# A change to a kernel

A Trainium2 kernel in raw Bass. Each change is traced through the code before it is run; then its result is given, and at the end why.

## The inputs

From the reference program:

~~~python
kernel_name = 'mk_adaln_d1_jaxref_r8_1b6c1e'
~~~

The reference program's inputs, by name, type and shape:

~~~text
L0_attn_hidden_states: float32 [2, 1024, 128]
L0_attn_W_in: float32 [512, 128]
L0_attn_W_x: float32 [40, 256]
L0_attn_W_dt: float32 [256, 8]
L0_attn_b_dt: float32 [256]
L0_attn_A_log: float32 [256, 16]
L0_attn_W_bc: float32 [32, 256]
L0_attn_W_zy: float32 [256, 256]
L0_attn_W_mix: float32 [256, 256]
L0_attn_D: float32 [256]
L0_attn_ln_gamma: float32 [256]
L0_attn_ln_beta: float32 [256]
L0_attn_W_out: float32 [128, 256]
L0_ffn_Ws1: float32 [128, 512]
L0_ffn_bs1: float32 [512]
L0_ffn_Ws2: float32 [256, 128]
L0_ffn_bs2: float32 [128]
L0_ffn_We1: float32 [12, 128, 768]
L0_ffn_be1: float32 [12, 768]
L0_ffn_We2: float32 [12, 384, 128]
L0_ffn_be2: float32 [12, 128]
L0_ffn_Wr: float32 [128, 12]
L0_ffn_br: float32 [12]
L0_c: float32 [2, 128]
L0_wmod: float32 [128, 768]
~~~

## The kernel

This version passes the check below. Parts that the changes do not touch are left out, as marked.

~~~python
import concourse.bass as bass
from concourse import mybir
from concourse.alu_op_type import AluOpType as ALU
from contextlib import ExitStack
import numpy as np
F32 = mybir.dt.float32
U32 = mybir.dt.uint32
ACT = mybir.ActivationFunctionType
AX = mybir.AxisListType
NB, L, DM = 2, 1024, 128
DI, NS, RK = 256, 16, 8
T = 256
NC = L // T
NT = T // 128
NTT = NB * NT
EV = 9
STEP = 0.99
EPS = 1e-5
NTILE = DI * NS // 128
NG = 8
UC = EV * NB
XW = DI + 2 * NS
NE, HR, HS = 12, 384, 256
TAU = 1.5
TOK = NB * T
def log1p_coefficients(degree):
    k = np.arange(degree + 1)
    at = 0.5 + 0.5 * np.cos(np.pi * (k + 0.5) / (degree + 1))
    fit = np.polynomial.chebyshev.Chebyshev.fit(at, np.log1p(at) / at, degree, domain=[0, 1])
    return [float(x) for x in fit.convert(kind=np.polynomial.polynomial.Polynomial).coef]
def adaln_block_kernel(nc, hidden, WinT, WxT, Wdt9, AlogS, WbcT, WzyT, WmixT, chanT, WoutT,
                       Ws1, bs1T, Ws2, bs2T, We1, be1T, We2, be2, Wr, br, cT, wmod, consts, out):
    ctx = ExitStack()
    with ctx:
        def sb(name, shape, dt=F32):
            return ctx.enter_context(nc.sbuf_tensor(name, shape, dt))
        def ps(name, shape):
            return ctx.enter_context(nc.psum_tensor(name, shape, F32))
        def sem(name):
            return ctx.enter_context(nc.semaphore(name))
        ident = sb("ident", [128, 128])
# ... lines 42 to 46 left out
        imix = sb("imix", [128, 2, DI])
        wbc = sb("wbc", [128, 2, 2 * NS])
# ... lines 49 to 65 left out
        X = sb("X", [128, NTT, DM])
# ... lines 67 to 70 left out
        delta = sb("delta", [128, NTT, DI])
        xm = sb("xm", [128, NTT, XW])
        decay = sb("decay", [128, NTILE, NB, T])
        yT = sb("yT", [128, NB, 2, T + 1])
# ... lines 75 to 77 left out
        xD = sb("xD", [128, NB, NT, DI])
        bcs = sb("bcs", [128, NT, 2, NS])
        sq = sb("sq", [128, NT, 2, NS])
        ss = sb("ss", [128, NT, 2])
        sdb = sb("sdb", [128, NT, 2])
        rn = sb("rn", [128, NT, 2])
        Bn = sb("Bn", [128, NT, NS])
        U = sb("U", [128, 4, NT, 8, 128])
        cexp = sb("cexp", [128, NT, NS, 32])
        crep = sb("crep", [128, NB, 4, T])
        hring = sb("hring", [128, 4, 4, T])
        gring = sb("gring", [128, 4, 4, T])
        yTs = sb("yTs", [128, 2, T])
        st = sb("st", [128, NTT, 6])
        mv = sb("mv", [128, NTT, 2])
        sd = sb("sd", [128, NTT])
# ... lines 94 to 98 left out
        yps = ps("yps", [128, 2, 512])
        mm = ps("mm", [128, 2, 512])
# ... lines 101 to 107 left out
        dt_exp = sem("dt_exp"); dt_relu = sem("dt_relu"); poly = sem("poly"); delta_ok = sem("delta_ok")
        drep_p = sem("drep_p"); drep_a = sem("drep_a"); dbank = sem("dbank"); decay_ok = sem("decay_ok")
        y_zero = sem("y_zero")
        mix_mm = sem("mix_mm"); bc_ok = sem("bc_ok"); m_step = sem("m_step"); bc_sd = sem("bc_sd")
        rn_ok = sem("rn_ok"); v_ok = sem("v_ok"); bn_ok = sem("bn_ok"); xd_ok = sem("xd_ok")
        cexp_ok = sem("cexp_ok"); crep_mm = sem("crep_mm"); crep_ok = sem("crep_ok")
        quarter = sem("quarter"); u_ok = sem("u_ok"); scanned = sem("scanned"); carried = sem("carried")
# ... lines 115 to 127 left out
        def alone(eng):
            eng.nop(nofuse=True)
# ... lines 130 to 143 left out
        NW = 14 + 2 + 2 + 2
        def geg(e):
            return hflat[:, (e % 2) * 1536:(e % 2) * 1536 + 1536].rearrange("p (k t) -> p k t", k=3)
        def actw(e):
            return gflat[:, (e % 2) * 1536:(e % 2) * 1536 + 1536].rearrange("p (k t) -> p k t", k=3)
# ... lines 149 to 161 left out
        def abank(n):
            return ups[:, n % 3, :]
        def gbank(n):
            return (ups[:, 3, :], yps[:, 0, :], yps[:, 1, :])[n % 3]
# ... lines 166 to 168 left out
            def load(dst, src, s=w_in):
                sp.dma_start(dst, src).then_inc(s, 16)
# ... lines 171 to 211 left out
        NFW = 3 + 2 * NE + 2
        @block.gpsimd
        def _(pool):
# ... lines 215 to 218 left out
            def multiply(u, b, first=False):
                for g in range(NG):
                    q = g // 2
                    if g == 0:
                        pool.wait_ge(crep_ok, u * 2 + 2)
                    pool.wait_ge(scanned, u * 16 + 2 * g + 2)
                    if not (first and g < 4):
                        pool.wait_ge(summed, u * 8 + g - 3)
                    nc.gpsimd.tensor_tensor(
                        gring[:, g % 4, :, :], hring[:, g % 4, :, :],
                        crep[:, b, q:q + 1, :].to_broadcast([128, 4, T]), ALU.mult).then_inc(g_ok, 1)
            with pool.Fori(0, NC) as c:
                pool.wait_ge(x_mid, c + 1)
                alone(pool)
                nc.gpsimd.memset(yT[:, :, :, :], 0.0).then_inc(y_zero, 1)
                pool.wait_ge(delta_ok, c + 1)
                alone(pool)
# ... lines 236 to 258 left out
        def _(act):
            A = nc.scalar.activation
            act.wait_ge(w_in, 16 * NW)
            A(silc[:, :], silc[:, :], ACT.Silu).then_inc(silu_c, 1)
            A(Aneg[:, :], Aneg[:, :], ACT.Exp).then_inc(a_exp, 1)
            def form(vu, b, first=False):
                act.wait_ge(bc_ok, vu + 1)
                A(sdb[:, :, :], ss[:, :, :], ACT.Sqrt).then_inc(bc_sd, 1)
                act.wait_ge(rn_ok, vu + 1)
                if first:
                    pass
                for tt in range(NT):
                    A(cexp[:, tt, :, :], bcs[:, tt, 1, :].rearrange("p (n o) -> p n o", o=1).to_broadcast([128, NS, 32]),
                      ACT.Copy, scale=rn[:, tt, 1:2]).then_inc(cexp_ok, 1)
                act.wait_ge(bn_ok, vu + 1)
                act.wait_ge(v_ok, vu + 1)
                for q in range(4):
                    if not first:
                        act.wait_ge(u_ok, vu * 16 + 4 * q - 12)
                    for n in range(4):
                        for tt in range(NT):
                            last = A(U[:, q, tt, :, 32 * n:32 * n + 32],
                                     v[:, b, tt, :].rearrange("p (k d) -> p k d", k=8),
                                     ACT.Copy, scale=Bn[:, tt, 4 * q + n:4 * q + n + 1])
                    last.then_inc(quarter, 1)
                    if q == 1:
                        act.wait_ge(crep_mm, vu + 1)
                        for k in range(2):
                            A(crep[:, b, 2 * k:2 * k + 2, :].rearrange("p q t -> p (q t)"), mm[:, k, :],
                              ACT.Copy).then_inc(crep_ok, 1)
            def normalise(w, b, last=False):
                for blk in range(2):
                    act.wait_ge(summed, w * 8 + 7 + blk)
                    A(yTs[:, blk, :], yps[:, blk, 0:T], ACT.Copy).then_inc(y_ev, 1)
                act.wait_ge(l_agg, w * 2 + 2)
                A(sd[:, 0:NT], mv[:, 0:NT, 1], ACT.Sqrt, bias=EPS).then_inc(l_sd, 1)
                act.wait_ge(n_T, w + 1)
                for blk in range(2):
                    src = mm[:, 1, blk * T:(blk + 1) * T]
                    if last:
                        A(yT[:, b, blk, 1:T + 1], src, ACT.Identity, bias=chan[:, blk, 1:2],
                          scale=chan[:, blk, 0:1]).then_inc(gy_ok, 1)
                    else:
                        A(gy[:, blk, :], src, ACT.Identity, bias=damp[:, blk, 1:2],
                          scale=damp[:, blk, 0:1]).then_inc(gy_ok, 1)
            with act.Fori(0, NC) as c:
                act.wait_ge(ln1_agg, c * NTT + NTT)
                A(sd[:, :], mv[:, :, 1], ACT.Sqrt, bias=EPS).then_inc(ln1_sd, 1)
                for k in range(2):
                    act.wait_ge(x_mm, c * 2 + k + 1)
                    A(xT[:, k, :], ups[:, k, :], ACT.Copy).then_inc(x_T, 1)
                act.wait_ge(setup_pool, 1)
                act.wait_ge(dl_mm, c + 1)
                A(dlow[0:RK, :], mm[0:RK, 1, :], ACT.Copy).then_inc(dl_sb, 1)
                act.wait_ge(dt_mm, c + 1)
                A(dabs, ups[:, 2:4, :].rearrange("p k t -> p (k t)"), ACT.Abs).then_inc(dt_abs, 1)
                act.wait_ge(dt_abs, c + 1)
                A(dexp_, dabs, ACT.Exp, scale=-1.0).then_inc(dt_exp, 1)
                A(drelu, ups[:, 2:4, :].rearrange("p k t -> p (k t)"), ACT.Relu).then_inc(dt_relu, 1)
                act.wait_ge(xm_mm, c + 1)
                A(xm[:, 0:2, :], mm[:, :, 0:XW], ACT.Copy).then_inc(xm_sb, 1)
                A(xm[:, 2:4, :], yps[:, :, 0:XW], ACT.Copy).then_inc(xm_sb, 1)
                act.wait_ge(delta_ok, c + 1)
                for k in range(2, 4):
                    A(drep[:, k, :, :, :],
                      delta[:, k, :].rearrange("p (k o d) -> p k o d", k=8, o=1).to_broadcast([128, 8, 4, 32]),
                      ACT.Copy).then_inc(drep_a, 1)
                act.wait_ge(a_neg, 1)
                for k in range(8):
# ... lines 328 to 331 left out
                                 scale=Aneg[:, tile:tile + 1])
                    last.then_inc(decay_ok, 1)
                form(c * UC, 0, first=True)
                form(c * UC + 1, 1)
                with act.Fori(0, EV - 1) as i:
                    u = c * UC + i * 2
                    normalise(u, 0)
                    form(u + 2, 0)
                    normalise(u + 1, 1)
                    form(u + 3, 1)
                normalise(c * UC + UC - 2, 0, last=True)
                normalise(c * UC + UC - 1, 1, last=True)
                for m in range(2):
                    act.wait_ge(z_mm, c * 2 + m + 1)
                    A(sT[:, m, :], ups[:, m, :], ACT.Silu).then_inc(z_silu, 1)
            act.wait_ge(fw_in, 16 * NFW)
            with act.Fori(0, NC) as c:
                act.wait_ge(f_agg, c * NTT + NTT)
                A(sd[:, :], mv[:, :, 1], ACT.Sqrt, bias=EPS).then_inc(f_sd, 1)
                act.wait_ge(r_dif, c + 1)
                A(er, dif, ACT.Exp).then_inc(r_e, 1)
                act.wait_ge(w_T, c + 1)
                A(wTs, mm[0:NE, 1, :], ACT.Copy).then_inc(w_Ts, 1)
                for e in range(NE + 1):
                    if e < NE:
                        act.wait_ge(wb_mm, c * NE + e + 1)
                        if e >= 2:
                            act.wait_ge(act_ok, c * NE + e - 1)
                        A(wbs[:, e % 2, :], mm[:, 1, :], ACT.Copy).then_inc(wb_sb, 1)
                    for k in range(3 if e < NE else 2):
                        n = 3 * e + k
# ... lines 363 to 365 left out
                        bias = be1s[:, e, 3 + k:4 + k] if e < NE else bs1s[:, 2 + k:3 + k]
                        A(gel[:, k, :], gbank(n), ACT.Gelu, bias=bias).then_inc(gelu, 1)
        @block.vector
        def _(dve):
            V = nc.vector
            dve.wait_ge(w_in, 16 * NW)
            V.tensor_scalar(imix[:, :, :], wxm[:, :, 0:DI], -1.0, None, ALU.mult).then_inc(setup_dve, 1)
            dve.wait_ge(setup_dve, 1)
            for k in range(2):
                V.tensor_tensor(imix[:, k, 128 * k:128 * k + 128], imix[:, k, 128 * k:128 * k + 128], ident[:, :],
                                ALU.add).then_inc(setup_dve, 1)
            V.tensor_scalar(damp[:, :, :], chan[:, :, :], STEP, None, ALU.mult).then_inc(setup_dve, 1)
            dve.sem_inc(x_mid, 1)
            dve.sem_inc(x_out, 1)
            dve.wait_ge(a_exp, 1)
            V.tensor_scalar(Aneg[:, :], Aneg[:, :], -1.0, None, ALU.mult).then_inc(a_neg, 1)
            dve.wait_ge(mod_mm, 1)
            V.tensor_copy(modT[:, :, :].rearrange("p k b -> p (k b)"), mm[:, 0, 0:6 * NB]).then_inc(mod_sb, 1)
            dve.wait_ge(mod_sb, 1)
            sgn, mag = modsg[:, 0, :], modsg[:, 1, :]
            flatm = modT[:, :, :].rearrange("p k b -> p (k b)")
            V.tensor_scalar(sgn, flatm, 0.0, 2.0, ALU.is_ge, ALU.mult).then_inc(gates, 1)
            V.tensor_scalar(mag, flatm, -1.0, None, ALU.mult).then_inc(gates, 1)
            dve.wait_ge(gates, 2)
            V.tensor_scalar(sgn, sgn, -1.0, None, ALU.add).then_inc(gates, 1)
            V.tensor_tensor(mag, mag, flatm, ALU.max).then_inc(gates, 1)
            dve.wait_ge(gates, 4)
            V.tensor_scalar(mag, mag, 0.25, None, ALU.max).then_inc(gates, 1)
            dve.wait_ge(gates, 5)
            V.tensor_tensor(mag, mag, sgn, ALU.mult).then_inc(gates, 1)
            dve.wait_ge(gates, 6)
            for k in (2, 5):
                V.tensor_copy(modT[:, k, :], mag[:, NB * k:NB * k + NB]).then_inc(gates, 1)
            for k in (1, 4):
                V.tensor_scalar(modT[:, k, :], modT[:, k, :], 1.0, None, ALU.add).then_inc(gates, 1)
            dve.wait_ge(gates, 10)
            def mixed(vu, b):
                row = slice(b * NT, (b + 1) * NT)
                dve.wait_ge(mix_mm, vu + 1)
                V.tensor_copy(bcs[:, :, :, :].rearrange("p t k n -> p t (k n)"), mm[:, :, DI:XW]).then_inc(m_step, 1)
                dve.wait_ge(m_step, vu * 3 + 1)
                V.tensor_tensor(sq[:, :, :, :], bcs[:, :, :, :], bcs[:, :, :, :], ALU.mult).then_inc(m_step, 1)
                dve.wait_ge(m_step, vu * 3 + 2)
                V.tensor_reduce(ss[:, :, :], sq[:, :, :, :], AX.X, ALU.add).then_inc(m_step, 1)
                dve.wait_ge(m_step, vu * 3 + 3)
                V.tensor_scalar(ss[:, :, :], ss[:, :, :], EPS * EPS, None, ALU.max).then_inc(bc_ok, 1)
                V.tensor_tensor(v[:, b, :, :], mm[:, :, 0:DI], delta[:, row, :], ALU.mult).then_inc(v_ok, 1)
                dve.wait_ge(bc_sd, vu + 1)
                V.reciprocal(rn[:, :, :], sdb[:, :, :]).then_inc(rn_ok, 1)
                dve.wait_ge(rn_ok, vu + 1)
                V.tensor_tensor(Bn[:, :, :], bcs[:, :, 0, :], rn[:, :, 0:1].to_broadcast([128, NT, NS]),
                                ALU.mult).then_inc(bn_ok, 1)
                V.tensor_tensor(xD[:, b, :, :], mm[:, :, 0:DI],
                                Dbc[:, :].rearrange("p (o d) -> p o d", o=1).to_broadcast([128, NT, DI]),
                                ALU.mult).then_inc(xd_ok, 1)
            def layer_norm(w, b):
                dve.wait_ge(y_t, w + 1)
                for tt in range(NT):
                    V.bn_stats(st[:, tt, :], mm[:, 0, tt * DI:(tt + 1) * DI]).then_inc(l_stat, 1)
                for tt in range(NT):
                    dve.wait_ge(l_stat, w * 2 + 1 + tt)
                    alone(dve)
                    V.bn_aggr(mv[:, tt, :], st[:, tt, :]).then_inc(l_agg, 1)
                dve.wait_ge(l_sd, w + 1)
                V.reciprocal(rs[:, 0:NT], sd[:, 0:NT]).then_inc(l_rs, 1)
                dve.wait_ge(l_rs, w + 1)
                for tt in range(NT):
                    V.tensor_scalar(nrm[:, tt, :], mm[:, 0, tt * DI:(tt + 1) * DI], mv[:, tt, 0:1], rs[:, tt:tt + 1],
                                    ALU.subtract, ALU.mult).then_inc(l_n, 1)
            def update(w, b, i, last=False):
                V.tensor_scalar(yT[:, b, :, 0], ylast[:, i + 1, b, :] if last else ylast[:, bass.ds(i + 1, 1), b, :].rearrange("p o k -> p (o k)"), 1.0, None, ALU.mult).then_inc(y_head, 1)
                dve.wait_ge(gy_ok, w * 2 + 2)
                if last:
                    dve.wait_ge(y_head, w + 1)
                    V.tensor_scalar(ylast[:, i + 1, b, :], yT[:, b, :, T], 1.0, None, ALU.mult).then_inc(y_tail, 1)
                else:
                    V.scalar_tensor_tensor(yT[:, b, :, 1:T + 1], yT[:, b, :, 1:T + 1], 1.0 - STEP, gy[:, :, :],
                                           ALU.mult, ALU.add).then_inc(y_new, 1)
            def keep(w, b, i, nth):
                dve.wait_ge(y_new, nth)
                V.tensor_scalar(ylast[:, bass.ds(i + 1, 1), b, :].rearrange("p o k -> p (o k)"), yT[:, b, :, T], 1.0, None, ALU.mult).then_inc(y_tail, 1)
            def scans(u, b, i, static, first=False, after=None):
                def car(t0, t1):
                    if static:
                        return hcar[:, i, b, t0:t1]
                    return hcar[:, bass.ds(i, 1), b, t0:t1].rearrange("p o k -> p (o k)")
                def carry(g):
                    dve.wait_ge(scanned, u * 16 + 2 * g + 2)
                    V.tensor_scalar(car(4 * g, 4 * g + 4), hring[:, g % 4, :, T - 1], 1.0, None, ALU.mult).then_inc(carried, 1)
                for g in range(NG):
                    for k in range(2):
                        dve.wait_ge(u_ok, u * 16 + 2 * g + k + 1)
                        if k == 0 and not (first and g < 4):
                            dve.wait_ge(g_ok, u * 8 + g - 3)
                        for j in (2 * k, 2 * k + 1):
                            tile = 4 * g + j
                            last = V.tensor_tensor_scan(
                                hring[:, g % 4, j, :], decay[:, tile, b, :],
                                ups[:, (2 * g + k) % 4, (j % 2) * T:(j % 2 + 1) * T],
                                car(tile, tile + 1), ALU.mult, ALU.add)
                        last.then_inc(scanned, 1)
                    if g >= 1:
                        carry(g - 1)
                    if after and g in after:
                        after[g]()
                carry(NG - 1)
            with dve.Fori(0, NC) as c:
                dve.wait_ge(x_in, c * 32 + 32)
                for k in range(NTT):
                    V.bn_stats(st[:, k, :], X[:, k, :]).then_inc(ln1_stat, 1)
                for k in range(NTT):
                    dve.wait_ge(ln1_stat, c * NTT + k + 1)
                    alone(dve)
                    V.bn_aggr(mv[:, k, :], st[:, k, :]).then_inc(ln1_agg, 1)
                dve.wait_ge(ln1_sd, c + 1)
                V.reciprocal(rs[:, :], sd[:, :]).then_inc(ln1_rs, 1)
                dve.wait_ge(ln1_rs, c + 1)
                for k in range(NTT):
# ... lines 484 to 490 left out
                dve.wait_ge(dt_exp, c + 1)
                V.tensor_scalar(dpoly, dexp_, coef[-1], None, ALU.mult).then_inc(poly, 1)
                for k, a in enumerate(coef[-2::-1]):
                    dve.wait_ge(poly, c * 10 + k + 1)
                    V.scalar_tensor_tensor(dpoly, dpoly, a, dexp_, ALU.add, ALU.mult).then_inc(poly, 1)
                dve.wait_ge(poly, c * 10 + 10)
                dve.wait_ge(dt_relu, c + 1)
                V.tensor_tensor(delta[:, :, :].rearrange("p k d -> p (k d)"), dpoly, drelu, ALU.add).then_inc(delta_ok, 1)
                dve.wait_ge(decay_ok, c * 8 + 8)
                mixed(c * UC, 0)
                scans(c * UC, 0, 0, True, first=True, after={5: lambda: mixed(c * UC + 1, 1)})
                with dve.Fori(0, EV - 1) as i:
                    u = c * UC + i * 2
                    n = c * (UC - 2) + i * 2
                    def upd(w, b, nth):
                        def go():
                            update(w, b, i)
                            keep(w, b, i, nth)
                        return go
                    scans(u + 1, 1, i, False, after={2: lambda: layer_norm(u, 0), 4: upd(u, 0, n + 1),
                                                     5: lambda: mixed(u + 2, 0)})
                    scans(u + 2, 0, i + 1, False, after={2: lambda: layer_norm(u + 1, 1), 4: upd(u + 1, 1, n + 2),
                                                         5: lambda: mixed(u + 3, 1)})
                w = c * UC + UC - 2
                scans(w + 1, 1, EV - 1, True, after={2: lambda: layer_norm(w, 0),
                                                     4: lambda: update(w, 0, EV - 1, last=True)})
                layer_norm(w + 1, 1)
                update(w + 1, 1, EV - 1, last=True)
                dve.wait_ge(z_silu, c * 2 + 2)
                V.tensor_tensor(sT[:, :, :].rearrange("p k (b t) -> p k b t", b=NB),
                                sT[:, :, :].rearrange("p k (b t) -> p k b t", b=NB),
                                yT[:, :, :, 1:T + 1].rearrange("p b k t -> p k b t"), ALU.mult).then_inc(s_ok, 1)
                dve.wait_ge(o_mm, c + 1)
                for b in range(NB):
                    V.tensor_scalar(xT[:, 0, b * T:(b + 1) * T], ups[:, 2, b * T:(b + 1) * T], modT[:, 2, b:b + 1],
                                    None, ALU.mult).then_inc(o_sc, 1)
                dve.wait_ge(o_t, c + 1)
                V.tensor_tensor(xmid[:, bass.ds(c, 1), :, :].rearrange("p o k d -> p (o k d)"),
                                ups[:, 3, :], X[:, :, :].rearrange("p k d -> p (k d)"), ALU.add).then_inc(x_mid, 1)
            with dve.Fori(0, NC) as c:
# ... lines 531 to 534 left out
                for k in range(NTT):
                    dve.wait_ge(f_stat, c * NTT + k + 1)
                    alone(dve)
                    V.bn_aggr(mv[:, k, :], st[:, k, :]).then_inc(f_agg, 1)
                dve.wait_ge(f_sd, c + 1)
                V.reciprocal(rs[:, :], sd[:, :]).then_inc(f_rs, 1)
                dve.wait_ge(f_rs, c + 1)
                for k in range(NTT):
# ... lines 543 to 577 left out
                for e in range(NE + 1):
                    for k in range(3 if e < NE else 2):
# ... lines 580 to 584 left out
                        dst = geg(e)[:, k, :] if e < NE else shg[:, k, :]
                        V.scalar_tensor_tensor(dst, abank(n), bias, gel[:, k, :], ALU.add, ALU.mult).then_inc(geglu, 1)
                dve.wait_ge(f_mm, c + 1)
                for b in range(NB):
# ... lines 589 to 594 left out
        def _(pe):
            MM = nc.tensor.matmul
            TR = nc.tensor.transpose
            pe.wait_ge(w_in, 16 * NW)
            pe.wait_ge(silu_c, 1)
            for k in range(6):
                last = MM(mm[:, 0, NB * k:NB * k + NB], wmods[:, DM * k:DM * k + DM], silc[:, :], start=True, stop=True)
            last.then_inc(mod_mm, 1)
            def mix(vu, b, first=False):
                for tt in range(NT):
                    MM(mm[:, tt, 0:XW], ident[:, :], xm[:, b * NT + tt, :], start=True, stop=False)
                    for k in range(2):
                        MM(mm[:, tt, 0:DI], yT[:, b, k, 1 + 128 * tt:129 + 128 * tt], imix[:, k, :], start=False, stop=False)
                    for k in range(2):
                        last = MM(mm[:, tt, DI:XW], yT[:, b, k, 128 * tt:128 * tt + 128], wbc[:, k, :],
                                  start=False, stop=(k == 1))
                last.then_inc(mix_mm, 1)
            def rep_c(vu, b):
                pe.wait_ge(cexp_ok, vu * 2 + 2)
                pe.wait_ge(v_ok, vu + 1)
                pe.wait_ge(xd_ok, vu + 1)
                for q in range(4):
                    for tt in range(NT):
                        last = TR(mm[:, q // 2, (q % 2) * T + 128 * tt:(q % 2) * T + 128 * tt + 128],
                                  cexp[:, tt, 4 * q:4 * q + 4, :].rearrange("p n d -> p (n d)"), ident[:, :])
                last.then_inc(crep_mm, 1)
            def start_y(u, b, first=False):
                if not first:
                    pe.wait_ge(y_ev, u * 2)
                pe.wait_ge(xd_ok, u + 1)
                for blk in range(2):
                    for tt in range(NT):
                        MM(yps[:, blk, 128 * tt:128 * tt + 128], xD[:, b, tt, 128 * blk:128 * blk + 128], ident[:, :],
                           start=(tt == 0), stop=False, skip_group_check=True)
            def reduce(u, g):
                pe.wait_ge(g_ok, u * 8 + g + 1)
                for j in range(4):
                    last = MM(yps[32 * j:32 * j + 32, g % 2, 0:T], sel[:, :], gring[:, g % 4, j, :],
                              start=False, stop=(g // 2 == 3), skip_group_check=True)
                last.then_inc(summed, 1)
            def inputs(u, g, first=False):
                q, blk = g // 2, g % 2
                for k in range(2):
                    if k == 0 and blk == 0:
                        pe.wait_ge(quarter, u * 4 + q + 1)
                    if not (first and g < 2):
                        pe.wait_ge(scanned, u * 16 + 2 * g + k - 3)
                    for j in (2 * k, 2 * k + 1):
                        for tt in range(NT):
                            last = TR(ups[:, (2 * g + k) % 4, (j % 2) * T + 128 * tt:(j % 2) * T + 128 * tt + 128],
                                      U[:, q, tt, 4 * blk + j, :], ident[:, :])
                    last.then_inc(u_ok, 1)
            def back_y(w):
                pe.wait_ge(y_ev, w * 2 + 2)
                for tt in range(NT):
                    for blk in range(2):
                        last = TR(mm[:, 0, tt * DI + 128 * blk:tt * DI + 128 * blk + 128],
                                  yTs[:, blk, 128 * tt:128 * tt + 128], ident[:, :])
                last.then_inc(y_t, 1)
            def forth_n(w):
                pe.wait_ge(l_n, w * 2 + 2)
                for blk in range(2):
                    for tt in range(NT):
                        last = TR(mm[:, 1, blk * T + 128 * tt:blk * T + 128 * tt + 128],
                                  nrm[:, tt, 128 * blk:128 * blk + 128], ident[:, :])
                last.then_inc(n_T, 1)
            def slot(u, b, first=False, prev=True, after=None):
                for g in range(NG):
                    inputs(u, g, first)
                    if g < 2:
                        if prev:
                            reduce(u - 1, 6 + g)
                    else:
                        if g == 2:
                            start_y(u, b, first)
                        reduce(u, g - 2)
                    if after and g in after:
                        after[g]()
            with pe.Fori(0, NC) as c:
                pe.wait_ge(ln1_n, c * NTT + NTT)
                if True:
# ... lines 676 to 680 left out
                for k in range(2):
                    MM(ups[:, k, :], winT[:, 128 * k:128 * k + 128], hT[:, :], start=True, stop=True).then_inc(x_mm, 1)
                pe.wait_ge(x_T, c * 2 + 2)
                for k in range(2):
# ... lines 685 to 711 left out
                pe.wait_ge(decay_ok, c * 8 + 8)
                def mix1():
                    pe.wait_ge(crep_ok, c * UC * 2 + 2)
                    mix(c * UC + 1, 1)
                slot(c * UC, 0, first=True, prev=False, after={4: mix1, 6: lambda: rep_c(c * UC + 1, 1)})
                with pe.Fori(0, EV - 1) as i:
                    u = c * UC + i * 2
                    n = c * (UC - 2) + i * 2
                    def chain(w, b, nth):
                        def back():
                            pe.wait_ge(crep_ok, w * 2 + 4)
                            back_y(w)
                        def forth():
                            forth_n(w)
                        def again():
                            pe.wait_ge(y_new, nth)
                            pe.wait_ge(y_head, w + 1)
                            mix(w + 2, b)
                        return {1: back, 3: forth, 4: again, 6: lambda: rep_c(w + 2, b)}
                    slot(u + 1, 1, after=chain(u, 0, n + 1))
                    slot(u + 2, 0, after=chain(u + 1, 1, n + 2))
                w = c * UC + UC - 2
                def back_last():
                    pe.wait_ge(crep_ok, w * 2 + 4)
                    back_y(w)
                slot(w + 1, 1, after={1: back_last, 3: lambda: forth_n(w)})
                reduce(w + 1, 6)
                reduce(w + 1, 7)
                pe.wait_ge(gy_ok, w * 2 + 2)
                back_y(w + 1)
                forth_n(w + 1)
                pe.wait_ge(gy_ok, w * 2 + 4)
                pe.wait_ge(y_head, w + 2)
                for m in range(2):
# ... lines 746 to 763 left out
            with pe.Fori(0, NC) as c:
# ... lines 765 to 780 left out
                NN = 3 * NE + 2
                def up(e):
                    for k in range(3 if e < NE else 2):
                        n = 3 * e + k
                        if n >= 3:
                            pe.wait_ge(geglu, c * NN + n - 2)
                        wa = we1[:, e, 128 * k:128 * k + 128] if e < NE else ws1[:, 128 * k:128 * k + 128]
                        wg = we1[:, e, HR + 128 * k:HR + 128 * k + 128] if e < NE else \
                            ws1[:, HS + 128 * k:HS + 128 * k + 128]
                        MM(abank(n), wa, hT[:, :], start=True, stop=True)
                        MM(gbank(n), wg, hT[:, :], start=True, stop=True).then_inc(ag_mm, 1)
# ... lines 792 to 823 left out
_SHAPE = (NB, L, DM)
def kernel(**inputs):
# ... lines 826 to 831 left out
    consts = _np.concatenate([eye, _np.tile(_np.eye(32, dtype=_np.float32), (4, 1)),
                              _np.tile(_np.arange(NE, dtype=_np.float32), (128, 1))], axis=1)
# ... lines 834 to 845 left out
    for name, x in lay.items():
        x = _np.ascontiguousarray(x)
        arrays[f"in_{name}"] = x
        args.append(nc.dram_tensor(f"in_{name}", x.shape, _mybir.dt.from_np(x.dtype), kind="ExternalInput").ap())
    args.append(nc.dram_tensor("out_0", _SHAPE, _mybir.dt.float32, kind="ExternalOutput").ap())
# ... lines 851 to 854 left out
~~~

## The check

Each version is built for the chip and then run in the instruction-level simulator with its race detector on. The run must end, and the outputs must be finite and agree with the reference within bounds. A version can fail by a data race, a semaphore race, a deadlock, NaN or inf, wrong values, a read of memory that it has not written, or a refusal by the build. The simulator fills memory that was never written with NaN and refuses most reads of bytes that still belong to an earlier tile.

## Change 1, to the kernel above

~~~diff
--- before.py
+++ after.py
@@ -23,6 +23,7 @@
 NE, HR, HS = 12, 384, 256
 TAU = 1.5
 TOK = NB * T
+PLACE = dict(D_STATS=5, D_NORM=6, D_UPDATE=8, D_NORMS=10, D_INPUTS=11)
 def log1p_coefficients(degree):
     k = np.arange(degree + 1)
     at = 0.5 + 0.5 * np.cos(np.pi * (k + 0.5) / (degree + 1))
@@ -81,7 +82,7 @@
         ss = sb("ss", [128, NT, 2])
         sdb = sb("sdb", [128, NT, 2])
         rn = sb("rn", [128, NT, 2])
-        Bn = sb("Bn", [128, NT, NS])
+        Bn = sb("Bn", [128, NB, NT, NS])
         U = sb("U", [128, 4, NT, 8, 128])
         cexp = sb("cexp", [128, NT, NS, 32])
         crep = sb("crep", [128, NB, 4, T])
@@ -108,7 +109,7 @@
         dt_exp = sem("dt_exp"); dt_relu = sem("dt_relu"); poly = sem("poly"); delta_ok = sem("delta_ok")
         drep_p = sem("drep_p"); drep_a = sem("drep_a"); dbank = sem("dbank"); decay_ok = sem("decay_ok")
         y_zero = sem("y_zero")
-        mix_mm = sem("mix_mm"); bc_ok = sem("bc_ok"); m_step = sem("m_step"); bc_sd = sem("bc_sd")
+        mix_mm = sem("mix_mm"); bc_mm = sem("bc_mm"); bc_ok = sem("bc_ok"); m_step = sem("m_step"); bc_sd = sem("bc_sd")
         rn_ok = sem("rn_ok"); v_ok = sem("v_ok"); bn_ok = sem("bn_ok"); xd_ok = sem("xd_ok")
         cexp_ok = sem("cexp_ok"); crep_mm = sem("crep_mm"); crep_ok = sem("crep_ok")
         quarter = sem("quarter"); u_ok = sem("u_ok"); scanned = sem("scanned"); carried = sem("carried")
@@ -261,37 +262,52 @@
             act.wait_ge(w_in, 16 * NW)
             A(silc[:, :], silc[:, :], ACT.Silu).then_inc(silu_c, 1)
             A(Aneg[:, :], Aneg[:, :], ACT.Exp).then_inc(a_exp, 1)
+            def v_times_b(vu, b, h, first=False):
+                q = h // 2
+                if h == 0:
+                    act.wait_ge(bn_ok, vu + 1)
+                    act.wait_ge(v_ok, vu + 1)
+                if not first and h % 2 == 0:
+                    act.wait_ge(u_ok, vu * 16 + 4 * q - 12)
+                for n in (2 * (h % 2), 2 * (h % 2) + 1):
+                    for tt in range(NT):
+                        last = A(U[:, q, tt, :, 32 * n:32 * n + 32],
+                                 v[:, b, tt, :].rearrange("p (k d) -> p k d", k=8),
+                                 ACT.Copy, scale=Bn[:, b, tt, 4 * q + n:4 * q + n + 1])
+                if h % 2:
+                    last.then_inc(quarter, 1)
             def form(vu, b, first=False):
                 act.wait_ge(bc_ok, vu + 1)
                 A(sdb[:, :, :], ss[:, :, :], ACT.Sqrt).then_inc(bc_sd, 1)
-                act.wait_ge(rn_ok, vu + 1)
-                if first:
-                    pass
+                v_times_b(vu, b, 0, first)
+                v_times_b(vu, b, 1, first)
                 for tt in range(NT):
                     A(cexp[:, tt, :, :], bcs[:, tt, 1, :].rearrange("p (n o) -> p n o", o=1).to_broadcast([128, NS, 32]),
                       ACT.Copy, scale=rn[:, tt, 1:2]).then_inc(cexp_ok, 1)
-                act.wait_ge(bn_ok, vu + 1)
-                act.wait_ge(v_ok, vu + 1)
-                for q in range(4):
-                    if not first:
-                        act.wait_ge(u_ok, vu * 16 + 4 * q - 12)
-                    for n in range(4):
-                        for tt in range(NT):
-                            last = A(U[:, q, tt, :, 32 * n:32 * n + 32],
-                                     v[:, b, tt, :].rearrange("p (k d) -> p k d", k=8),
-                                     ACT.Copy, scale=Bn[:, tt, 4 * q + n:4 * q + n + 1])
-                    last.then_inc(quarter, 1)
-                    if q == 1:
-                        act.wait_ge(crep_mm, vu + 1)
-                        for k in range(2):
-                            A(crep[:, b, 2 * k:2 * k + 2, :].rearrange("p q t -> p (q t)"), mm[:, k, :],
-                              ACT.Copy).then_inc(crep_ok, 1)
-            def normalise(w, b, last=False):
-                for blk in range(2):
-                    act.wait_ge(summed, w * 8 + 7 + blk)
-                    A(yTs[:, blk, :], yps[:, blk, 0:T], ACT.Copy).then_inc(y_ev, 1)
-                act.wait_ge(l_agg, w * 2 + 2)
-                A(sd[:, 0:NT], mv[:, 0:NT, 1], ACT.Sqrt, bias=EPS).then_inc(l_sd, 1)
+                v_times_b(vu, b, 2, first)
+                v_times_b(vu, b, 3, first)
+                act.wait_ge(crep_mm, vu + 1)
+                for k in range(2):
+                    A(crep[:, b, 2 * k:2 * k + 2, :].rearrange("p q t -> p (q t)"), mm[:, k, :],
+                      ACT.Copy).then_inc(crep_ok, 1)
+            def slot(u, b, norm=True, last=False, nxt=True, first=False):
+                w, o = u - 1, 1 - b
+                if norm:
+                    for blk in range(2):
+                        act.wait_ge(summed, w * 8 + 7 + blk)
+                        A(yTs[:, blk, :], yps[:, blk, 0:T], ACT.Copy).then_inc(y_ev, 1)
+                v_times_b(u, b, 4, first)
+                if norm:
+                    act.wait_ge(l_agg, w * 2 + 2)
+                    A(sd[:, 0:NT], mv[:, 0:NT, 1], ACT.Sqrt, bias=EPS).then_inc(l_sd, 1)
+                v_times_b(u, b, 5, first)
+                if norm:
+                    evac_norm(w, o, last)
+                v_times_b(u, b, 6, first)
+                v_times_b(u, b, 7, first)
+                if nxt:
+                    form(u + 1, o)
+            def evac_norm(w, b, last=False):
                 act.wait_ge(n_T, w + 1)
                 for blk in range(2):
                     src = mm[:, 1, blk * T:(blk + 1) * T]
@@ -332,15 +348,19 @@
                                  scale=Aneg[:, tile:tile + 1])
                     last.then_inc(decay_ok, 1)
                 form(c * UC, 0, first=True)
-                form(c * UC + 1, 1)
+                slot(c * UC, 0, norm=False, first=True)
                 with act.Fori(0, EV - 1) as i:
                     u = c * UC + i * 2
-                    normalise(u, 0)
-                    form(u + 2, 0)
-                    normalise(u + 1, 1)
-                    form(u + 3, 1)
-                normalise(c * UC + UC - 2, 0, last=True)
-                normalise(c * UC + UC - 1, 1, last=True)
+                    slot(u + 1, 1)
+                    slot(u + 2, 0)
+                w = c * UC + UC - 2
+                slot(w + 1, 1, last=True, nxt=False)
+                for blk in range(2):
+                    act.wait_ge(summed, (w + 1) * 8 + 7 + blk)
+                    A(yTs[:, blk, :], yps[:, blk, 0:T], ACT.Copy).then_inc(y_ev, 1)
+                act.wait_ge(l_agg, (w + 1) * 2 + 2)
+                A(sd[:, 0:NT], mv[:, 0:NT, 1], ACT.Sqrt, bias=EPS).then_inc(l_sd, 1)
+                evac_norm(w + 1, 1, last=True)
                 for m in range(2):
                     act.wait_ge(z_mm, c * 2 + m + 1)
                     A(sT[:, m, :], ups[:, m, :], ACT.Silu).then_inc(z_silu, 1)
@@ -399,26 +419,28 @@
             for k in (1, 4):
                 V.tensor_scalar(modT[:, k, :], modT[:, k, :], 1.0, None, ALU.add).then_inc(gates, 1)
             dve.wait_ge(gates, 10)
-            def mixed(vu, b):
-                row = slice(b * NT, (b + 1) * NT)
-                dve.wait_ge(mix_mm, vu + 1)
-                V.tensor_copy(bcs[:, :, :, :].rearrange("p t k n -> p t (k n)"), mm[:, :, DI:XW]).then_inc(m_step, 1)
+            def norms(vu, b):
+                dve.wait_ge(bc_mm, vu + 1)
+                V.tensor_copy(bcs[:, :, :, :].rearrange("p t k n -> p (t k n)"), mm[:, 1, 0:NT * 2 * NS]).then_inc(m_step, 1)
                 dve.wait_ge(m_step, vu * 3 + 1)
                 V.tensor_tensor(sq[:, :, :, :], bcs[:, :, :, :], bcs[:, :, :, :], ALU.mult).then_inc(m_step, 1)
                 dve.wait_ge(m_step, vu * 3 + 2)
                 V.tensor_reduce(ss[:, :, :], sq[:, :, :, :], AX.X, ALU.add).then_inc(m_step, 1)
                 dve.wait_ge(m_step, vu * 3 + 3)
                 V.tensor_scalar(ss[:, :, :], ss[:, :, :], EPS * EPS, None, ALU.max).then_inc(bc_ok, 1)
-                V.tensor_tensor(v[:, b, :, :], mm[:, :, 0:DI], delta[:, row, :], ALU.mult).then_inc(v_ok, 1)
+            def inputs(vu, b):
+                row = slice(b * NT, (b + 1) * NT)
                 dve.wait_ge(bc_sd, vu + 1)
                 V.reciprocal(rn[:, :, :], sdb[:, :, :]).then_inc(rn_ok, 1)
                 dve.wait_ge(rn_ok, vu + 1)
-                V.tensor_tensor(Bn[:, :, :], bcs[:, :, 0, :], rn[:, :, 0:1].to_broadcast([128, NT, NS]),
+                V.tensor_tensor(Bn[:, b, :, :], bcs[:, :, 0, :], rn[:, :, 0:1].to_broadcast([128, NT, NS]),
                                 ALU.mult).then_inc(bn_ok, 1)
-                V.tensor_tensor(xD[:, b, :, :], mm[:, :, 0:DI],
+                dve.wait_ge(mix_mm, vu + 1)
+                V.tensor_tensor(v[:, b, :, :], mm[:, 0, :].rearrange("p (t d) -> p t d", t=NT), delta[:, row, :], ALU.mult).then_inc(v_ok, 1)
+                V.tensor_tensor(xD[:, b, :, :], mm[:, 0, :].rearrange("p (t d) -> p t d", t=NT),
                                 Dbc[:, :].rearrange("p (o d) -> p o d", o=1).to_broadcast([128, NT, DI]),
                                 ALU.mult).then_inc(xd_ok, 1)
-            def layer_norm(w, b):
+            def stats(w):
                 dve.wait_ge(y_t, w + 1)
                 for tt in range(NT):
                     V.bn_stats(st[:, tt, :], mm[:, 0, tt * DI:(tt + 1) * DI]).then_inc(l_stat, 1)
@@ -426,6 +448,7 @@
                     dve.wait_ge(l_stat, w * 2 + 1 + tt)
                     alone(dve)
                     V.bn_aggr(mv[:, tt, :], st[:, tt, :]).then_inc(l_agg, 1)
+            def normalise(w):
                 dve.wait_ge(l_sd, w + 1)
                 V.reciprocal(rs[:, 0:NT], sd[:, 0:NT]).then_inc(l_rs, 1)
                 dve.wait_ge(l_rs, w + 1)
@@ -444,6 +467,8 @@
             def keep(w, b, i, nth):
                 dve.wait_ge(y_new, nth)
                 V.tensor_scalar(ylast[:, bass.ds(i + 1, 1), b, :].rearrange("p o k -> p (o k)"), yT[:, b, :, T], 1.0, None, ALU.mult).then_inc(y_tail, 1)
+            def at(**steps):
+                return {PLACE[k]: f for k, f in steps.items()}
             def scans(u, b, i, static, first=False, after=None):
                 def car(t0, t1):
                     if static:
@@ -464,10 +489,13 @@
                                 ups[:, (2 * g + k) % 4, (j % 2) * T:(j % 2 + 1) * T],
                                 car(tile, tile + 1), ALU.mult, ALU.add)
                         last.then_inc(scanned, 1)
-                    if g >= 1:
-                        carry(g - 1)
-                    if after and g in after:
-                        after[g]()
+                        if k == 0:
+                            if g >= 1:
+                                carry(g - 1)
+                            if after and 2 * g in after:
+                                after[2 * g]()
+                    if after and 2 * g + 1 in after:
+                        after[2 * g + 1]()
                 carry(NG - 1)
             with dve.Fori(0, NC) as c:
                 dve.wait_ge(x_in, c * 32 + 32)
@@ -497,8 +525,9 @@
                 dve.wait_ge(dt_relu, c + 1)
                 V.tensor_tensor(delta[:, :, :].rearrange("p k d -> p (k d)"), dpoly, drelu, ALU.add).then_inc(delta_ok, 1)
                 dve.wait_ge(decay_ok, c * 8 + 8)
-                mixed(c * UC, 0)
-                scans(c * UC, 0, 0, True, first=True, after={5: lambda: mixed(c * UC + 1, 1)})
+                norms(c * UC, 0)
+                inputs(c * UC, 0)
+                scans(c * UC, 0, 0, True, first=True, after=at(D_NORMS=lambda: norms(c * UC + 1, 1), D_INPUTS=lambda: inputs(c * UC + 1, 1)))
                 with dve.Fori(0, EV - 1) as i:
                     u = c * UC + i * 2
                     n = c * (UC - 2) + i * 2
@@ -507,14 +536,18 @@
                             update(w, b, i)
                             keep(w, b, i, nth)
                         return go
-                    scans(u + 1, 1, i, False, after={2: lambda: layer_norm(u, 0), 4: upd(u, 0, n + 1),
-                                                     5: lambda: mixed(u + 2, 0)})
-                    scans(u + 2, 0, i + 1, False, after={2: lambda: layer_norm(u + 1, 1), 4: upd(u + 1, 1, n + 2),
-                                                         5: lambda: mixed(u + 3, 1)})
+                    scans(u + 1, 1, i, False, after=at(
+                        D_STATS=lambda: stats(u), D_NORM=lambda: normalise(u), D_UPDATE=upd(u, 0, n + 1),
+                        D_NORMS=lambda: norms(u + 2, 0), D_INPUTS=lambda: inputs(u + 2, 0)))
+                    scans(u + 2, 0, i + 1, False, after=at(
+                        D_STATS=lambda: stats(u + 1), D_NORM=lambda: normalise(u + 1), D_UPDATE=upd(u + 1, 1, n + 2),
+                        D_NORMS=lambda: norms(u + 3, 1), D_INPUTS=lambda: inputs(u + 3, 1)))
                 w = c * UC + UC - 2
-                scans(w + 1, 1, EV - 1, True, after={2: lambda: layer_norm(w, 0),
-                                                     4: lambda: update(w, 0, EV - 1, last=True)})
-                layer_norm(w + 1, 1)
+                scans(w + 1, 1, EV - 1, True, after=at(
+                    D_STATS=lambda: stats(w), D_NORM=lambda: normalise(w),
+                    D_UPDATE=lambda: update(w, 0, EV - 1, last=True)))
+                stats(w + 1)
+                normalise(w + 1)
                 update(w + 1, 1, EV - 1, last=True)
                 dve.wait_ge(z_silu, c * 2 + 2)
                 V.tensor_tensor(sT[:, :, :].rearrange("p k (b t) -> p k b t", b=NB),
@@ -600,15 +633,29 @@
             for k in range(6):
                 last = MM(mm[:, 0, NB * k:NB * k + NB], wmods[:, DM * k:DM * k + DM], silc[:, :], start=True, stop=True)
             last.then_inc(mod_mm, 1)
-            def mix(vu, b, first=False):
+            def mix_x(b):
                 for tt in range(NT):
-                    MM(mm[:, tt, 0:XW], ident[:, :], xm[:, b * NT + tt, :], start=True, stop=False)
+                    MM(mm[:, 0, tt * DI:(tt + 1) * DI], ident[:, :], xm[:, b * NT + tt, 0:DI], start=(tt == 0),
+                       stop=False, skip_group_check=True)
+            def mix_bc(b):
+                for tt in range(NT):
+                    MM(mm[:, 1, 2 * NS * tt:2 * NS * (tt + 1)], ident[:, :], xm[:, b * NT + tt, DI:XW],
+                       start=(tt == 0), stop=False, skip_group_check=True)
+            def mix_y(vu, b):
+                for tt in range(NT):
                     for k in range(2):
-                        MM(mm[:, tt, 0:DI], yT[:, b, k, 1 + 128 * tt:129 + 128 * tt], imix[:, k, :], start=False, stop=False)
+                        last = MM(mm[:, 1, 2 * NS * tt:2 * NS * (tt + 1)], yT[:, b, k, 128 * tt:128 * tt + 128],
+                                  wbc[:, k, :], start=False, stop=(k == 1), skip_group_check=True)
+                last.then_inc(bc_mm, 1)
+                for tt in range(NT):
                     for k in range(2):
-                        last = MM(mm[:, tt, DI:XW], yT[:, b, k, 128 * tt:128 * tt + 128], wbc[:, k, :],
-                                  start=False, stop=(k == 1))
+                        last = MM(mm[:, 0, tt * DI:(tt + 1) * DI], yT[:, b, k, 1 + 128 * tt:129 + 128 * tt],
+                                  imix[:, k, :], start=False, stop=(k == 1), skip_group_check=True)
                 last.then_inc(mix_mm, 1)
+            def mix(vu, b):
+                mix_x(b)
+                mix_bc(b)
+                mix_y(vu, b)
             def rep_c(vu, b):
                 pe.wait_ge(cexp_ok, vu * 2 + 2)
                 pe.wait_ge(v_ok, vu + 1)
@@ -658,9 +705,11 @@
                         last = TR(mm[:, 1, blk * T + 128 * tt:blk * T + 128 * tt + 128],
                                   nrm[:, tt, 128 * blk:128 * blk + 128], ident[:, :])
                 last.then_inc(n_T, 1)
-            def slot(u, b, first=False, prev=True, after=None):
+            def slot(u, b, after, first=False, prev=True):
                 for g in range(NG):
                     inputs(u, g, first)
+                    for f in after.get((g, 0), ()):
+                        f()
                     if g < 2:
                         if prev:
                             reduce(u - 1, 6 + g)
@@ -668,8 +717,8 @@
                         if g == 2:
                             start_y(u, b, first)
                         reduce(u, g - 2)
-                    if after and g in after:
-                        after[g]()
+                    for f in after.get((g, 1), ()):
+                        f()
             with pe.Fori(0, NC) as c:
                 pe.wait_ge(ln1_n, c * NTT + NTT)
                 if True:
@@ -713,7 +762,7 @@
                 def mix1():
                     pe.wait_ge(crep_ok, c * UC * 2 + 2)
                     mix(c * UC + 1, 1)
-                slot(c * UC, 0, first=True, prev=False, after={4: mix1, 6: lambda: rep_c(c * UC + 1, 1)})
+                slot(c * UC, 0, {(4, 1): [mix1], (6, 1): [lambda: rep_c(c * UC + 1, 1)]}, first=True, prev=False)
                 with pe.Fori(0, EV - 1) as i:
                     u = c * UC + i * 2
                     n = c * (UC - 2) + i * 2
@@ -723,18 +772,21 @@
                             back_y(w)
                         def forth():
                             forth_n(w)
+                            mix_x(b)
                         def again():
+                            pe.wait_ge(gy_ok, w * 2 + 2)
+                            mix_bc(b)
                             pe.wait_ge(y_new, nth)
                             pe.wait_ge(y_head, w + 1)
-                            mix(w + 2, b)
-                        return {1: back, 3: forth, 4: again, 6: lambda: rep_c(w + 2, b)}
-                    slot(u + 1, 1, after=chain(u, 0, n + 1))
-                    slot(u + 2, 0, after=chain(u + 1, 1, n + 2))
+                            mix_y(w + 2, b)
+                        return {(1, 1): [back], (3, 0): [forth], (4, 0): [again], (6, 1): [lambda: rep_c(w + 2, b)]}
+                    slot(u + 1, 1, chain(u, 0, n + 1))
+                    slot(u + 2, 0, chain(u + 1, 1, n + 2))
                 w = c * UC + UC - 2
                 def back_last():
                     pe.wait_ge(crep_ok, w * 2 + 4)
                     back_y(w)
-                slot(w + 1, 1, after={1: back_last, 3: lambda: forth_n(w)})
+                slot(w + 1, 1, {(1, 1): [back_last], (3, 0): [lambda: forth_n(w)]})
                 reduce(w + 1, 6)
                 reduce(w + 1, 7)
                 pe.wait_ge(gy_ok, w * 2 + 2)
~~~

### Trace

1. The diff, in order.
 - `PLACE` maps step names to half-group positions.
 - `Bn` gains an NB axis, adding 128 bytes per partition.
 - Semaphore `bc_mm` is new.
 - ACT: `form` loses its `rn_ok` wait and builds only quarters 0 and 1 of `U`. `slot` builds quarters 2 and 3, mixed with the norm work; `evac_norm` is split off.
 - DVE: `mixed` becomes `norms` (mm bank 1, columns 0:64) and `inputs` (mm bank 0). `layer_norm` becomes `stats` and `normalise`. The carry moves to after the k=0 scan.
 - PE: `mix` becomes `mix_x` (bank 0), `mix_bc` (bank 1) and `mix_y`. `slot` takes keys (g, 0/1), and `mix_x` moves to (3,0).

2. Removed wait `act.wait_ge(rn_ok, vu + 1)`. Does the cexp read of `rn[:, tt, 1:2]` still follow the reciprocal? `v_times_b(vu, b, 0)` waits `bn_ok >= vu+1`. The DVE issues that increment's instruction only after `dve.wait_ge(rn_ok, vu + 1)`. The reciprocal is complete, and so is the `bcs` copy. `bn_ok` carries the order.

3. PSUM layout. With NT=2, x goes to bank 0 columns 0:256 and 256:512, and bc goes to bank 1 columns 0:32 and 32:64. `mm[:, 1, 0:NT * 2 * NS]` is columns 0:64 in order t,(k n), matching `bcs` as "p (t k n)". `mm[:, 0, :]` viewed as t=2, d=256 matches `v` and `xD`. Each VectorE instruction has one PSUM input. Shapes agree.

4. Accumulation bits. In bank 0, tt=0 has start=True and clears the bank's bits; tt=1 without start finds its columns clear and overwrites, as the Trainium skill's PSUM page states for disjoint columns. `mix_y` then adds. Could another start reach bank 0 between `mix_x` at (3,0) and `mix_y` at (4,0)? PE runs `reduce(s,1)` (yps), `inputs(s,4)` (ups) and `mix_bc` (bank 1). None touches bank 0. Bank 1 follows the same scheme: both tt of `mix_bc`, then `mix_y`. Sums are right.

5. `mix_x` overwrites bank 0 early. Readers of bank 0 for w are `stats` and `normalise`. `forth_n(w)` runs first and waits `l_n >= w*2+2`, which is both final `tensor_scalar` reads. `mix_bc` overwrites bank 1, last read by `evac_norm`; PE waits `gy_ok >= w*2+2`, both evacuations. `norms` reads bank 1 while PE writes only bank 0, since `bc_mm` follows the last bank 1 matmul. `rep_c` writes both banks after `cexp_ok`, `v_ok` and `xd_ok`, all after those reads. `back_y` waits `crep_ok >= w*2+4`, slot w+1's two evacuations. No collision is found.

6. `yT` reads in `mix_y`: the bc part reads columns 0:256, including the head column. Before either part PE waits `y_new` and `y_head >= w+1`. `mix_x` and `mix_bc` read `xm`, not `yT`. Ordered.

7. Deadlock, first slot (relative u=0). ACT `form(0)`: DVE `norms(0)` gives bc_ok 1, Sqrt gives bc_sd 1, DVE `inputs(0)` gives bn_ok and v_ok. Quarters reach 2, then crep, then slot halves 4-7 with first=True bring quarter to 4. PE groups 0-3 need quarter 2, groups 4-7 up to 4. mix1 at (4,1) needs crep_ok 2, already raised. DVE scans g=5,k=0 needs u_ok 11 from `inputs(0,5)`, then `norms(1)` waits bc_mm 2 from mix1. ACT `form(1)` supplies bc_sd 2, and DVE `inputs(1)` follows at place 11. `rep_c(1)` at (6,1) waits on cexp_ok 4. It moves.

8. Deadlock, middle slot s, w=s-1. PE runs inputs 0 and 1 and the last reduces; ACT raises y_ev; PE (1,1) raises y_t. PE `inputs(s,2)` lets DVE finish g=2 and do `stats`. ACT does half 4 (u_ok >= 16s-4, groups up to 5 of s-1), meets l_agg, raises l_sd, and does half 5, quarter 4s+3. DVE scans g=3,k=0 from `inputs(s,3)`, then normalises. Is PE held before supplying that? No, `forth` sits after `inputs(s,3)`. n_T lets ACT raise gy_ok.
 PE then runs `inputs(s,4)` before (4,0). DVE place 8 follows scan g=4,k=0, needing u_ok 16s+9 and g_ok 8s+1. The first is from `inputs(s,4)`, whose scanned waits of 16s+5 and 16s+6 are met by groups 0-2. The second comes from Pool with crep_ok 2s+2. Update raises y_new and PE proceeds. No cycle.
 After that, scan g=5,k=0 needs `inputs(s,5)`, issued after (4,0); ACT finishes halves 6 and 7 on u_ok >= 16s before `form(s+1)`. `form(s+1)` half 0 needs u_ok 16s+4 and half 2 needs 16s+12-4=16s+8: groups 1 and 3 of s, both issued.

9. Last slot: w=UC-2, `slot(w+1, 1, last=True, nxt=False)`, o=0. ACT evacuates w into yT[0], then halves 6 and 7. PE finishes groups and reduces 6 and 7, waits gy_ok w*2+2 and does `back_y(w+1)`. ACT's tail waits the same summed counts, l_agg and n_T in an order DVE's `stats`, `normalise`, `update` can meet. `yTs` is rewritten after n_T(w), hence after `back_y(w)`. It ends.

10. Reuse of SBUF. `bcs` and `rn` (single): old cexp reads are covered by `rep_c`'s cexp_ok before a later bc_mm. `ss`: the old Sqrt read is covered by bc_sd. `Bn[b]` and `v[b]` for vu: last read was half 7 of vu-2, before the Sqrt of `form(vu)` in ACT's FIFO queue, and also through quarter, u_ok and scanned. `Bn` needs two copies because halves 4-7 of u can precede only `form(u+1)`'s own use; they are all issued before its Sqrt. `U` halves 4 and 6 have the u_ok waits, and odd halves share the quarter of the even one. `crep[b]`: `rep_c(vu)` at (6,1) of slot vu-1 comes after `reduce(vu-2,7)`, so Pool is done reading. `xD[b]`: read by `start_y(vu-2)`, before mix_mm for vu.

11. Carry: `carry(g-1)` after scan (g,0) waits `scanned >= 16u+2g`, exactly group g-1's second increment. `hring` slot (g-1)%4 is rewritten only at g+3, and the following slot of the same batch reads `hcar` later. Closed by that wait.

12. Counts and names: m_step stays 3 per vu, y_ev and l_agg 2 per w. `evac_norm` is defined before `slot` is called. The first call of mix and rep_c lies in left-out PE lines; `mix` no longer accepts `first`, and the printed call passes none. The `drep` aliases are also left out, but DVE waits all of `decay_ok` before `norms`, which gates `form`. No space sum is formed for 128 bytes.

13. Weighing: no fault was found on the printed lines. The riskiest new access is `mix_x` into bank 0 at (3,0), closed by `pe.wait_ge(l_n, w * 2 + 2)`, followed by `mix_bc`, closed by `pe.wait_ge(gy_ok, w * 2 + 2)`. The forecast is that the version passes.

Verdict before the run: it passes the check (chance of passing: 88 in 100).

### Result

The version passed the check.

## Why change 1 passed

A near version failed with a data race:

~~~text
PsumBankConflict: PSUM bank conflict (core 0): DVE READ(mm) and the earlier PE WRITE(mm) both use PSUM bank 6, partitions 0-31, and nothing orders them: the earlier instruction is PE instruction #66 and engine DVE is only synchronized with PE instructions through #64.
Prior Instruction I-2918 :  PE Matmult out=[dt.float32@mm_set:[[1024, 128], [1, 256]]] in=[dt.float32@imix_set+256:[[512, 128], [1, 256]], dt.float32@yT_set+258:[[1028, 128], [1, 128]]] start_tensor_calc=False stop_tensor_calc=True tile_size=(128, 128) tile_position=(0, 0) 
[cut]
~~~

From that version to this one (the hunks that bear on the fault; 2 others are left out):

~~~diff
--- before.py
+++ after.py
@@ -422,5 +422,5 @@
             def norms(vu, b):
                 dve.wait_ge(bc_mm, vu + 1)
-                V.tensor_copy(bcs[:, :, :, :].rearrange("p t k n -> p t (k n)"), mm[:, :, DI:XW]).then_inc(m_step, 1)
+                V.tensor_copy(bcs[:, :, :, :].rearrange("p t k n -> p (t k n)"), mm[:, 1, 0:NT * 2 * NS]).then_inc(m_step, 1)
                 dve.wait_ge(m_step, vu * 3 + 1)
                 V.tensor_tensor(sq[:, :, :, :], bcs[:, :, :, :], bcs[:, :, :, :], ALU.mult).then_inc(m_step, 1)
@@ -634,20 +634,26 @@
                 last = MM(mm[:, 0, NB * k:NB * k + NB], wmods[:, DM * k:DM * k + DM], silc[:, :], start=True, stop=True)
             last.then_inc(mod_mm, 1)
-            def mix_x(vu, b, tt):
-                MM(mm[:, tt, 0:XW], ident[:, :], xm[:, b * NT + tt, :], start=True, stop=False)
+            def mix_x(b):
+                for tt in range(NT):
+                    MM(mm[:, 0, tt * DI:(tt + 1) * DI], ident[:, :], xm[:, b * NT + tt, 0:DI], start=(tt == 0),
+                       stop=False, skip_group_check=True)
+            def mix_bc(b):
+                for tt in range(NT):
+                    MM(mm[:, 1, 2 * NS * tt:2 * NS * (tt + 1)], ident[:, :], xm[:, b * NT + tt, DI:XW],
+                       start=(tt == 0), stop=False, skip_group_check=True)
             def mix_y(vu, b):
                 for tt in range(NT):
                     for k in range(2):
-                        last = MM(mm[:, tt, DI:XW], yT[:, b, k, 128 * tt:128 * tt + 128], wbc[:, k, :],
-                                  start=False, stop=False)
+                        last = MM(mm[:, 1, 2 * NS * tt:2 * NS * (tt + 1)], yT[:, b, k, 128 * tt:128 * tt + 128],
+                                  wbc[:, k, :], start=False, stop=(k == 1), skip_group_check=True)
                 last.then_inc(bc_mm, 1)
                 for tt in range(NT):
                     for k in range(2):
-                        last = MM(mm[:, tt, 0:DI], yT[:, b, k, 1 + 128 * tt:129 + 128 * tt], imix[:, k, :],
-                                  start=False, stop=(k == 1))
+                        last = MM(mm[:, 0, tt * DI:(tt + 1) * DI], yT[:, b, k, 1 + 128 * tt:129 + 128 * tt],
+                                  imix[:, k, :], start=False, stop=(k == 1), skip_group_check=True)
                 last.then_inc(mix_mm, 1)
             def mix(vu, b):
-                for tt in range(NT):
-                    mix_x(vu, b, tt)
+                mix_x(b)
+                mix_bc(b)
                 mix_y(vu, b)
             def rep_c(vu, b):
~~~

The place most likely to break is the early release of `norms`. `bc_mm` is raised before the four `imix` matmuls of `mix_y`, so the DVE copy runs beside them. It is safe because those matmuls write only `mm[:, 0, ...]`, while the copy reads `mm[:, 1, 0:NT * 2 * NS]`, finished before `bc_mm`. `inputs` touches bank 0 only after `dve.wait_ge(mix_mm, vu + 1)`.

The near version kept each tile's x and bc columns in one bank, and `norms` read `mm[:, :, DI:XW]`, both banks, after `bc_mm` alone. The message's write has `imix_set+256` and `yT_set+258`: k=1, tt=0, b=0, output 256 wide at the start of `mm`. It is the second matmul after the increment. That fits PE #66, with DVE synchronized through #64, the last bc matmul. The reading instruction is cut from the message; it is likely the `norms` copy.

The columns are disjoint, so the deciding rule is per bank. The message states it, and the Trainium skill's PSUM page gives it too: two engines in one bank and quadrant collide whatever the address. That page measures wrong reads and an error status on trn2, so harm on a chip is expected (not run). The kernel before the change avoided this with a single increment, `mix_mm`, after all matmuls.

The trace in hindsight. The forecast was right. Step 5 decided it: "`bc_mm` follows the last bank 1 matmul". Step 3 supplies the layout.

Step 10, "`Bn` needs two copies", is false: `inputs` writes `Bn` after `bc_sd`, whose Sqrt follows halves 4-7 of the previous unit on ACT, so one copy would also be ordered (not run).

Step 11 is false about `hcar`. The next slot of the same batch uses another `i`, so it does not read the columns just written; the same `i` and `b` read them in the next pass of the `NC` loop. "Closed by that wait" is false for that read: the `scanned` wait precedes the carry write, and orders it only after the scans that wrote `hring` and read the old `hcar` values. The later read is covered by waits in between on DVE instructions issued after the carry, such as the `scanned` waits of later slots.

Step 12 rests partly on left-out lines, the first mix and `rep_c` calls; the pass settles those for the simulator.

To carry over. When a matmul group's completion signal is split so that a reader starts earlier, check that every later matmul before the next signal writes no PSUM bank and quadrant the reader touches, unless PE first waits for the reader. Disjoint columns in one bank and quadrant are not enough.
